# A change to a kernel

A Trainium2 kernel in Tile for eight cores. Each change is traced through the code before it is run; then its result is given, and at the end why.

## The inputs

From the reference program:

~~~python
kernel_name = 'mk_cond_resid_d4_seqx_r4_5e9815'
~~~

The reference program's inputs, by name, type and shape, before any split over the cores:

~~~text
x: bfloat16 [64, 64, 256]
cond_1024: bfloat16 [64, 256]
L0_cond_Wx: bfloat16 [256, 256]
L0_cond_Wh: bfloat16 [256, 256]
L0_cond_b: bfloat16 [256]
L1_cond_WQ_w: bfloat16 [256, 1024]
L1_cond_WQ_b: bfloat16 [1024]
L1_cond_WK_w: bfloat16 [256, 1024]
L1_cond_WK_b: bfloat16 [1024]
L1_cond_WV_w: bfloat16 [256, 1024]
L1_cond_WV_b: bfloat16 [1024]
L1_cond_WO_w: bfloat16 [1024, 256]
L1_cond_WO_b: bfloat16 [256]
L2_cond_Wx: bfloat16 [256, 1024]
L2_cond_Wh: bfloat16 [256, 1024]
L2_cond_b: bfloat16 [1024]
L3_cond_Wx: bfloat16 [256, 256]
L3_cond_Wh: bfloat16 [256, 256]
L3_cond_b: bfloat16 [256]
~~~

## The kernel

This version passes the check below. Parts that the changes do not touch are left out, as marked.

~~~python
import bisect
from concourse import mybir
from concourse.masks import make_identity
F = mybir.dt.float32
B = mybir.dt.bfloat16
AF = mybir.ActivationFunctionType
OP = mybir.AluOpType
AX = mybir.AxisListType
ET = mybir.EngineType
T = 64
NB = 8
ABLK = [(8 * i, 8 * i + 8) for i in range(8)]
OBLK = [(0, 16), (16, 32), (32, 48), (48, 56), (56, 60), (60, 62), (62, 63), (63, 64)]
S3 = [0, 4, 8, 16, 24, 32, 40, 48, 52, 56, 58, 60, 61, 62, 63, 64]
LAT = {("P", "A"): .178, ("P", "D"): .178, ("A", "P"): .175, ("A", "D"): .153, ("A", "A"): .2, ("A", "G"): .18,
       ("D", "P"): .15, ("D", "A"): .137, ("D", "D"): .132, ("D", "G"): .17, ("G", "P"): .2, ("G", "D"): .2,
       ("G", "A"): .2, ("G", "G"): .2, ("P", "P"): 0.0, ("P", "G"): .2}
class Plan:
    def __init__(self, nbank):
        self.busy = {e: [] for e in "PADG"}
        self.wr = {}
        self.rd = {}
        self.xb = {}
        self.banks = [[] for _ in range(nbank)]
        self.ops = []
        self.log = None
    def ready(self, key, t):
        self.wr[key] = (t, None)
    def when(self, eng, dur, r=(), w=(), x=None, after=0.0, pad=0.0):
        lat = lambda e: 0.0 if e is None else LAT[(e, eng)] + (pad if e != eng or eng in "AD" else 0.0)
        t = after
        for k in r:
            if k in self.wr:
                e, en = self.wr[k]
                t = max(t, e + lat(en))
        for k in w:
            if k in self.wr:
                e, en = self.wr[k]
                t = max(t, e + (lat(en) if en != eng else 0.0))
            for en, e in self.rd.get(k, {}).items():
                t = max(t, e + (lat(en) if en != eng else 0.0))
        return self.fit(eng, t, dur, x)
    def op(self, eng, dur, fn, r=(), w=(), x=None, after=0.0, pad=0.0):
        t = self.when(eng, dur, r, w, x, after, pad)
        e = t + dur
        iv = self.busy[eng]
        bisect.insort(iv, (t, e))
        undo = [(iv, (t, e))]
        if x:
            lst = self.xb.setdefault(x, [])
            ent = (t, e, eng)
            bisect.insort(lst, ent)
            undo.append((lst, ent))
        sav = []
        for k in r:
            d = self.rd.setdefault(k, {})
            sav.append((d, eng, d.get(eng)))
            d[eng] = max(d.get(eng, 0.0), e)
        sw = []
        for k in w:
            sw.append((k, self.wr.get(k), self.rd.get(k)))
            self.wr[k] = (e, eng)
            self.rd[k] = {}
        rec = (t, len(self.ops), fn)
        self.ops.append(rec)
        if self.log is not None:
            self.log.append((undo, sav, sw))
        return t, e
    def fit(self, eng, t, dur, x):
        iv = self.busy[eng]
        while True:
            i = max(bisect.bisect_right(iv, (t, 1e9)) - 1, 0)
            while i < len(iv):
                s, e = iv[i]
                if e <= t:
                    i += 1
                elif s >= t + dur:
                    break
                else:
                    t = e
                    i += 1
            if not x:
                return t
            bump = None
            for s, e, en in self.xb.get(x, ()):
                if en == eng:
                    continue
                if t < e + LAT[(en, eng)] and t + dur + LAT[(eng, en)] > s:
                    bump = max(bump or 0.0, e + LAT[(en, eng)])
            if bump is None:
                return t
            t = bump
# ... lines 93 to 127 left out
PEC = [.000834]
def tp(n, cols):
    return n * max(.0272, cols * PEC[0] + .0025)
def ta(n, psum=True):
    return (.053 if psum else .095) + n * .000833
def td(n, fast=False):
    return .07 + n * (.00053 if fast else .00105)
def tg(n):
    return .09 + n * .0022
def input_shard_spec():
    s = ("core_a", "core_b", "hbm")
    return {"x": (s, None, None), "cond_1024": (s, None)}
def kernel(tc, ins, outs):
# ... lines 141 to 143 left out
    P = Plan(4)
    PEC[0] = .000834
    def mm(o, l, r, start=False):
        return pe.matmul(o, l, r, start=start, stop=True, skip_group_check=True)
    with (
        tc.tile_pool(name="cst", bufs=1) as cst,
        tc.psum_pool(name="pp", bufs=1) as pp,
    ):
        def sb(name, shape, dt):
            return cst.tile(shape, dt, name=name)
        every = [sb(f"every{b}", [128, 8, 256], B) for b in range(len(OBLK))]
        with tc.collective(replica_groups=[list(range(8))], shared_outs=[e[0:(b - a) * NB] for e, (a, b) in zip(every, OBLK)],
                           sems=len(OBLK)) as cc:
            BA = pp.tile([128, 4, 16 * NB], F, name="BA")
            BB = pp.tile([128, 4, 16 * NB], F, name="BB")
            GFO = pp.tile([128, 4, 16 * NB], F, name="GFO")
            CT = pp.tile([128, 2, 64], F, name="CT")
            AT = [pp.tile([128, 512], F, name=f"at{i}") for i in range(4)]
            b0 = sb("b0", [2, 128], B)
# ... lines 163 to 166 left out
            xv = ins["x"].rearrange("n (b t) d -> b t n d", b=4)
            def bload(eng, dst, nm):
                eng.dma_start(out=dst, in_=ins[nm].rearrange("(c p) -> c p", p=128))
            def xload(b):
                sp.dma_start(out=xr[:, b, :], in_=xv[b])
            def wload(eng, name, k, m):
                w = sb("w_" + name, [128, k, m], B)
                eng.dma_start(out=w[:], in_=ins[name].rearrange("(k p) m -> p k m", p=128))
                return w
# ... lines 176 to 180 left out
            I = sb("I", [128, 128], B)
            E2 = sb("E2", [128, 32], B)
            Kb = sb("Kb", [128, 8, T + 2, NB], B)
# ... lines 184 to 186 left out
            maskf = sb("maskf", [128, 8], F)
            mt = sb("mt", [128, 16, 8], F)
            Sel = sb("Sel", [128, 24, 2, 64], B)
            avx = sb("avx", [128, 8 * 130], B)
            H0, H2, H3 = (sb(n, [128, 2, T, 6, NB], B) for n in ("H0", "H2", "H3"))
            zz = sb("zz", [128, 512], B)
            with tc.manual_schedule():
                dve.memset(zz[:], 0.0)
                dve.memset(warm[:], 0.0)
                for _ in range(7):
                    mm(GFO[:], zz[:, 0:128], zz[:], start=True)
                make_identity(nc, I[:])
                W0x = wload(act, "L0_cond_Wx", 2, 256)
                W0h = wload(act, "L0_cond_Wh", 2, 256)
                bload(act, brow[boff["L3_cond_b"]:boff["L3_cond_b"] + 2, :], "L3_cond_b")
                act.activation(warm[:], warm[:], AF.Sigmoid)
                xload(0)
# ... lines 204 to 208 left out
                WK = wload(sp, "L1_cond_WK_w", 2, 1024)
                WQ = wload(sp, "L1_cond_WQ_w", 2, 1024)
                WV = wload(sp, "L1_cond_WV_w", 2, 1024)
                WO = wload(sp, "L1_cond_WO_w", 8, 256)
# ... lines 213 to 237 left out
            xT = sb("xT", [128, 2, T, NB], B)
            b0T = sb("b0T", [128, 2], B)
            bT = sb("bT", [128, 36], B)
            bF = sb("bF", [128, 36], F)
            cT = sb("cT", [128, 2, NB], B)
            X1, X2, X3, X4 = (sb(n, [128, 2, T, NB], B) for n in ("X1", "X2", "X3", "X4"))
            akx = sb("akx", [128, 8, NB, 2], B)
            Y = sb("Y", [128, 256], B)
            def two(name, shape, dt):
                return [sb(f"{name}{i}", shape, dt) for i in range(2)]
            Q_ = two("Q", [128, 8, 128], B)
            prod_ = two("prod", [128, 3, 8, 128], B)
            V_ = two("V", [128, 3, 8, 128], B)
            att_ = two("att", [128, 8, 128], B)
            SS_ = two("SS", [128, 4, 16], F)
            sm_ = two("sm", [128, NB, 16], F)
            mx_ = two("mx", [128, 16], F)
            sd_ = two("sd", [128, 4, 16], F)
            e1_ = two("e1", [128, 4, 16], F)
            e2_ = two("e2", [128, 4, 16], F)
            su_ = two("su", [128, 16], F)
            pT_ = two("pT", [128, 128], B)
            pax_ = two("pax", [128, NB, 16], B)
            PA_ = two("PA", [128, 128], B)
            gf_ = two("gf", [128, 2, 8], F)
            go_ = two("go", [128, 2, 8], F)
            xo_ = [sb(f"xo{b}", [128, 256], B) for b in range(len(OBLK))]
            for k, t in [("x0", 2.7), ("c", 3.4), ("b0", 4.2), ("W0x", 3.4), ("W0h", 4.1), ("b", 5.4), ("WK", 7.4), ("WQ", 9.0),
                         ("WV", 10.5), ("WO", 12.1), ("x1", 12.3), ("W2x", 13.9), ("W2h", 15.5), ("x2", 15.7), ("x3", 15.9), ("W3x", 16.3),
                         ("W3h", 16.7), ("I", 1.9), ("Sel", 9.7), ("mt", 4.2), ("avx", 10.7)]:
                P.ready(k, t)
            def bcast(t, off, n, w):
                return t[:, off:off + n].unsqueeze(2).broadcast_to([128, n, w])
            def at_group(steps, pad=.05):
                def place(t):
                    fill, s, e, last = [], None, 0.0, {}
                    for eng, dur, fn, r, w in steps:
                        aft = t
                        for en, x in last.items():
                            aft = max(aft, x + (LAT[(en, eng[0])] + pad if en == "P" and eng != "P" else 0.0))
                        if len(eng) > 1:
                            ends = [P.when(g, d, r, w, None, aft, pad) + d for g, d in zip(eng, dur)]
                            i = 0 if ends[0] <= ends[1] + .1 else 1
                            eng, dur, fn = eng[i], dur[i], fn[i]
                        a, b = P.op(eng, dur, (lambda fn=fn, fill=fill: fn(AT[fill[0]])), r, w, after=aft, pad=pad)
                        last[eng] = b
                        s = a if s is None else min(s, a)
                        e = max(e, b)
                    return s - .02, e + .2, fill
                P.group(place)
            def keys(nm, ts, *rest):
                return [(nm, t) + rest for t in ts]
            def xtrans(b):
                def f1(bk):
                    for c in range(2):
                        mm(bk[:, c * 128:(c + 1) * 128], xr[:, b, c * 128:(c + 1) * 128], I[:], start=(c == 0))
                def f2(bk):
                    dve.tensor_copy(xT[:, :, b * 16:(b + 1) * 16, :], bk[:, 0:256].rearrange("p (c t n) -> p c t n", c=2, n=NB))
                at_group([("P", .14, f1, [f"x{b}", "I"], []), ("D", td(256), f2, [], keys("xT", range(b * 16, b * 16 + 16)))])
            def rows_T(src, k, dst, key, dkey, nch=1):
                def f1(bk):
                    for c in range(nch):
                        mm(bk[:, c * k:(c + 1) * k], src[:, c * 128:(c + 1) * 128], I[0:k, 0:k], start=(c == 0))
                def f2(bk):
                    dve.tensor_copy(dst, bk[:, 0:nch * k])
                at_group([("P", .06, f1, [key, "I"], []), ("D", td(nch * k), f2, [], [dkey])])
            rows_T(crow, 8, cT[:].rearrange("p c n -> p (c n)"), "c", "cT", 2)
            xtrans(0)
            rows_T(b0, 2, b0T[:], "b0", "b0T")
            def ring(Pt, c0, nch, size, t0, t1):
                s = (t0 % size) * NB
                return Pt[:, c0:c0 + nch, s:s + (t1 - t0) * NB]
            def rkeys(R, ts):
                return [(R[4], t % R[2]) for t in ts]
            def reseed(R, bt, off, bk, t0, t1):
                Pt, c0, size, nch, nm = R
                P.op("D", td(nch * 8 * (t1 - t0)),
                     lambda: dve.tensor_copy(ring(Pt, c0, nch, size, t0, t1), bcast(bt, off, nch, (t1 - t0) * NB)),
                     [bk], rkeys(R, range(t0, t1)), x=nm[0], pad=.03)
            def proj(R, W, wk_, col, X, xk, t0, t1, coff=0):
                Pt, c0, size, _, nm = R
                def f():
                    for m in range(2):
                        for k in range(2):
                            mm(ring(Pt, c0 + coff + m, 1, size, t0, t1), W[:, k, col + m * 128:col + (m + 1) * 128], X[:, k, t0:t1, :])
                P.op("P", tp(4, (t1 - t0) * 8), f, [wk_] + keys(xk, range(t0, t1)), rkeys(R, range(t0, t1)), x=nm[0], pad=.03)
            def rec(R, W, wk_, col, Hs, hk, t, coff=0, pad=0.0, wide=6):
                Pt, c0, size, _, nm = R
                def f():
                    for m in range(2):
                        c = c0 + coff + m
                        e = (c * size + t % size + 1) * NB
                        n = 1 if t == 0 else min(wide, e // NB)
                        o = Pt[:].rearrange("p c w -> p (c w)")[:, e - n * NB:e]
                        for k in range(2):
                            mm(o, W[:, k, col + m * 128:col + (m + 1) * 128],
                               cT[:, k, :] if t == 0 else Hs[:, k, t - 1, 6 - n:6, :])
                P.op("P", tp(4, 8 * wide), f, [wk_, "cT" if t == 0 else (hk, t - 1), (hk, "z", t // 8), (nm, t % size)], [(nm, t % size, coff)], x=nm[0], pad=pad)
            R0 = (BA, 0, 16, 2, ("BA", 0))
            R3 = (BB, 0, 16, 2, ("BB", 0))
            RF = (GFO, 0, 16, 4, ("GFO", 0))
            RI = (BA, 2, 16, 2, ("BA", 2))
            RG = (BB, 2, 16, 2, ("BB", 2))
            def seed(R, bt, off, bk, start):
                Pt, c0, size, n, nm = R
                s_, _ = P.op("P", tp(1, n * 128), lambda: mm(Pt[:, c0:c0 + n, :], I[:], bcast(bt, off, n, 128), start=start),
                     [bk, "I"] + ([] if start else [nm[0]]), rkeys(R, range(16)) + ([nm[0]] if start else []), x=nm[0])
                if Pt is GFO:
                    P.gfo = [s_]
            l0n = [0]
            def l0_until(t):
                while l0n[0] <= min(t, T - 1):
# ... lines 350 to 352 left out
                    if s % 8 == 0:
                        if s >= 16:
                            reseed(R0, b0T, 0, "b0T", s, s + 8)
                        proj(R0, W0x, "W0x", 0, xT, "xT", s, s + 8)
                    rec(R0, W0h, "W0h", 0, H0, "H0", s, wide=4 if s < 9 else 6)
                    P.op("A", ta(16), lambda s=s: act.activation(H0[:, :, s, 5, :], ring(BA, 0, 2, 16, s, s + 1), AF.Tanh),
                         [(("BA", 0), s % 16, 0)], [("H0", s), (("BA", 0), s % 16)], x="BA")
                    l0n[0] += 1
            def cond_proj(W, wk_, nm, readers):
                def f(bk):
                    mm(bk[:, 0:64], I[:], bcast(bT, boff[nm], 8, NB), start=True)
                    for c in range(8):
                        for k in range(2):
                            mm(bk[:, c * 8:c * 8 + 8], W[:, k, c * 128:(c + 1) * 128], cT[:, k, :])
                at_group([("P", tp(17, 8), f, [wk_, "bT", "cT", "I"], [])] + readers)
            def a_setup_k():
                cond_proj(WK, "WK", "L1_cond_WK_b", [
                    ("D", td(128), lambda bk: dve.tensor_tensor(
                        akx[:].rearrange("p c n g -> p (c n) g"), bk[:, 0:64].unsqueeze(2).broadcast_to([128, 64, 2]),
                        E2[:, 0:2].unsqueeze(1).broadcast_to([128, 64, 2]), OP.mult), [], ["akx"])])
            def a_setup_v():
                def cp(bk, g):
                    q = slice(g * 64, (g + 1) * 64)
                    dst = avx[q, :].rearrange("p (c x) -> p c x", x=130)[:, :, 0:128].rearrange("p c (n h) -> p c n h", h=16)[:, :, :, g]
                    act.activation(dst, bk[q, 0:64].rearrange("p (c n) -> p c n", n=NB), AF.Copy)
                cond_proj(WV, "WV", "L1_cond_WV_b", [
                    ("A", ta(64), lambda bk, g=g: cp(bk, g), [], ["avx"]) for g in range(2)])
                at_group([("P", tp(1, 256), lambda bk, c=c: mm(bk[:, 0:256], avx[:, c * 128:(c + 1) * 128], WO[:, c, :], start=(c == 0)),
                           ["avx", "WO"], []) for c in range(8)] + [
                          ("A", ta(256), lambda bk: act.activation(Y[:], bk[:, 0:256], AF.Copy), [], ["Y"])])
            def attn_block(b):
                t0, t1 = ABLK[b]
                nt = t1 - t0
                CB = nt * NB
                R = slice(0, CB)
# ... lines 388 to 391 left out
                cg = 32 // nt
                early = b < 2
                slack = -.2 if early else .6
                pb = nt <= 8
                Q, prod, V, att, p = Q_[z], prod_[z], V_[z], att_[z], pbuf[z]
                SS, sm, mx, sd, e1, e2, su = (q[z][R] for q in (SS_, sm_, mx_, sd_, e1_, e2_, su_))
                pT, pax, PA = pT_[z], pax_[z][R], PA_[z]
                mk = maskf[R].unsqueeze(2).broadcast_to([CB, NB, 16])
                def tn(ap):
                    return ap.rearrange("p c (t n) -> p c t n", n=NB)
                def vec(n, fast, f, r, w, pd=.04):
                    dD, dG = td(n, fast), tg(n)
                    eD = P.when("D", dD, r, w, None, 0.0, pd) + dD
                    eG = P.when("G", dG, r, w, None, 0.0, pd) + dG
                    if eG <= eD + slack:
                        P.op("G", dG, lambda: f(pool), r, w, pad=pd)
                    else:
                        P.op("D", dD, lambda: f(dve), r, w, pad=pd)
                vec(2 * kw, True, lambda e: e.tensor_tensor(X1[:, :, k0:k1, :], xT[:, :, k0:k1, :], H0[:, :, k0:k1, 5, :], OP.add),
                    keys("xT", range(k0, k1)) + keys("H0", range(k0, k1)), keys("X1", range(k0, k1)))
                for c0 in range(0, 8, cg):
                    cs = range(c0, c0 + cg)
                    sl = slice(c0, c0 + cg)
                    for isk in (True, False):
# ... lines 416 to 419 left out
                        if pb:
                            def f0(bk, bo=bo, wd=wd, c0=c0):
                                mm(bk[:, 0:cg * wd], I[:], bcast(bT, boff[bo] + c0, cg, wd), start=True)
                            steps = [("P", tp(1, cg * wd), f0, xk if b else xk[:3], [])]
                        else:
                            steps = []
                        for i, c in enumerate(cs):
                            def f1(bk, i=i, c=c, W=W, ta_=ta_, tb_=tb_, wd=wd):
                                for k in range(2):
                                    mm(bk[:, i * wd:(i + 1) * wd], W[:, k, c * 128:(c + 1) * 128], X1[:, k, ta_:tb_, :],
                                       start=(not pb and i == 0 and k == 0))
                            steps.append(("P", tp(2, wd), f1, xk, []))
                        if pb:
                            def f2(bk, isk=isk, ta_=ta_, tb_=tb_, wd=wd, sl=sl):
                                dst = Kb[:, sl, ta_ + 1:tb_ + 1, :] if isk else tn(Q[:, sl, R])
                                act.activation(dst, bk[:, 0:cg * wd].rearrange("p (c t n) -> p c t n", c=cg, n=NB), AF.Copy)
                            def f3(bk, isk=isk, ta_=ta_, tb_=tb_, wd=wd, sl=sl):
                                dst = Kb[:, sl, ta_ + 1:tb_ + 1, :] if isk else tn(Q[:, sl, R])
                                dve.tensor_copy(dst, bk[:, 0:cg * wd].rearrange("p (c t n) -> p c t n", c=cg, n=NB))
                            steps.append(("AD", (ta(cg * wd), td(cg * wd)), (f2, f3), [], sum(wks, [])))
                        else:
                            for i, c in enumerate(cs):
                                def f2(bk, i=i, c=c, isk=isk, ta_=ta_, tb_=tb_, wd=wd, bo=bo):
                                    dst = Kb[:, c, ta_ + 1:tb_ + 1, :] if isk else Q[:, c, R].rearrange("p (t n) -> p t n", n=NB)
                                    act.activation(dst, bk[:, i * wd:(i + 1) * wd].rearrange("p (t n) -> p t n", n=NB), AF.Identity,
                                                   bias=bF[:, boff[bo] + c:boff[bo] + c + 1])
                                def f3(bk, i=i, c=c, isk=isk, ta_=ta_, tb_=tb_, wd=wd, bo=bo):
                                    dst = Kb[:, c, ta_ + 1:tb_ + 1, :] if isk else Q[:, c, R].rearrange("p (t n) -> p t n", n=NB)
                                    dve.tensor_scalar(dst, bk[:, i * wd:(i + 1) * wd].rearrange("p (t n) -> p t n", n=NB),
                                                      bF[:, boff[bo] + c:boff[bo] + c + 1], None, OP.add)
                                steps.append(("AD", (ta(wd) + .095, td(wd)), (f2, f3), ["bF"], wks[i]))
                        at_group(steps)
                    for j in range(3):
                        vec(cg * CB, True, lambda e, j=j, sl=sl: e.tensor_tensor(
                            tn(prod[:, j, sl, R]), tn(Q[:, sl, R]), Kb[:, sl, t0 + j:t1 + j, :], OP.mult),
                            [("Q", z, c) for c in cs] + [("K", c, t) for c in cs for t in range(t0 + j - 1, t1 + j - 1)],
                            [("prod", z, j, c) for c in cs])
                if b == 0:
                    a_setup_k()
                def fs(bk, j, cs):
                    Sa = bk[R, 128:256].rearrange("p (n h) -> p n h", n=NB)
                    for c in cs:
                        if j == 3:
                            mm(Sa[:, :, 2 * c:2 * c + 2], Q[:, c, R], akx[:, c, :, :], start=(c == 0))
                        else:
                            mm(bk[R, 16 * j + 2 * c:16 * j + 2 * c + 32], prod[:, j, c, R], E2[:])
                allp = [("prod", z, j, c) for j in range(3) for c in range(8)]
                steps = [("P", tp(4, 8), lambda bk, j=j, c0=c0: fs(bk, j, range(c0, c0 + 4)),
                          ["akx"] + [("Q", z, c) for c in range(8)] + ([] if early else allp)
                          if j == 3 else [("prod", z, j, c) for c in range(c0, c0 + 4)], [])
                         for j in (3, 0, 1, 2) for c0 in (0, 4)]
                steps += [("D", td(128), lambda bk: dve.tensor_tensor(sm, bk[R, 128:256].rearrange("p (n h) -> p n h", n=NB), mk, OP.mult),
                           ["maskf"], [("sm", z)]),
                          ("A", ta(48), lambda bk: act.activation(SS[:, 0:3, :], bk[R, 0:48].rearrange("p (j h) -> p j h", j=3), AF.Copy),
                           [], [("SS", z)])]
                at_group(steps)
                def D(n, f, r, w):
                    P.op("D", td(n), f, [(k, z) for k in r], [(k, z) for k in w], pad=.03)
                D(128, lambda: dve.tensor_reduce(SS[:, 3, :], sm.rearrange("p n h -> p h n"), AX.X, OP.add), ["sm"], ["SS3"])
                D(64, lambda: dve.tensor_reduce(mx, SS.rearrange("p j h -> p h j"), AX.X, OP.max), ["SS", "SS3"], ["mx"])
                D(64, lambda: dve.tensor_tensor(sd, SS, mx.unsqueeze(1).broadcast_to([CB, 4, 16]), OP.subtract), ["SS", "SS3", "mx"], ["sd"])
                P.op("A", ta(64, False), lambda: act.activation(e2, sd, AF.Sigmoid, scale=-1.0), [("sd", z)], [("e2", z)], pad=.03)
                P.op("D", .48, lambda: dve.reciprocal(e1, e2), [("e2", z)], [("e1", z)], pad=.03)
                D(64, lambda: dve.tensor_reduce(su, e1.rearrange("p j h -> p h j"), AX.X, OP.add), ["e1"], ["su"])
                D(16, lambda: dve.tensor_scalar(su, su, -4.0, None, OP.add), ["su"], ["su"])
                P.op("D", .18, lambda: dve.reciprocal(su, su), [("su", z)], [("su", z)], pad=.03)
                D(64, lambda: dve.scalar_tensor_tensor(p[R, 0:64].rearrange("p (j h) -> p j h", j=4), e1, -1.0,
                                                       su.unsqueeze(1).broadcast_to([CB, 4, 16]), OP.add, OP.mult), ["e1", "su"], ["p"])
                at_group([("P", .04, lambda bk: mm(bk[0:128, R], p[R, :], I[R, R], start=True), [("p", z), "I"], []),
                          ("D", td(CB), lambda bk: dve.tensor_copy(pT[:, R], bk[0:128, R]), [], [("pT", z)])])
                for c0 in range(0, 8, cg):
                    cs = range(c0, c0 + cg)
                    sl = slice(c0, c0 + cg)
                    for j in range(3):
                        def f1(bk, j=j, cs=cs):
                            for i, c in enumerate(cs):
                                mm(bk[:, i * CB:(i + 1) * CB], Sel[:, j * 8 + c, :, :].rearrange("p g d -> p (g d)"), pT[:, R], start=(i == 0))
                        def f2(bk, j=j, sl=sl):
                            dve.tensor_tensor(tn(V[:, j, sl, R]), bk[:, 0:cg * CB].rearrange("p (c t n) -> p c t n", c=cg, n=NB),
                                              Kb[:, sl, t0 + j:t1 + j, :], OP.mult)
                        at_group([("P", tp(cg, CB), f1, ["Sel", ("pT", z)], []),
                                  ("D", td(cg * CB), f2, [("K", c, t) for c in cs for t in range(t0 + j - 1, t1 + j - 1)],
                                   [("V", z, j, c) for c in cs])])
                        if j == 0 or nt == 4:
                            continue
                        a, akey = (V[:, 0], ("V", z, 0)) if j == 1 else (att, ("att", z))
                        vec(cg * CB, True, lambda e, a=a, j=j, sl=sl: e.tensor_tensor(att[:, sl, R], a[:, sl, R], V[:, j, sl, R], OP.add),
                            [akey + (c,) for c in cs] + [("V", z, j, c) for c in cs], [("att", z, c) for c in cs])
                vec(128, False, lambda e: e.tensor_tensor(pax, p[R, 48:64].unsqueeze(1).broadcast_to([CB, NB, 16]), mk, OP.mult),
                    [("p", z), "maskf"], [("pax", z)])
# ... lines 510 to 513 left out
                def fo(bk, c):
                    for m in range(2):
                        mm(bk[:, m * CB:(m + 1) * CB], WO[:, c, m * 128:(m + 1) * 128], att[:, c, R], start=(c == 0 and m == 0))
                def fo2(bk):
                    for m in range(2):
                        mm(bk[:, m * CB:(m + 1) * CB], Y[:, m * 128:(m + 1) * 128], PA[:, R])
                if nt == 4:
                    def fov(bk, j, cs):
                        for c in cs:
                            for m in range(2):
                                mm(bk[:, m * CB:(m + 1) * CB], WO[:, c, m * 128:(m + 1) * 128], V[:, j, c, R], start=(j == 0 and c == 0 and m == 0))
                    steps = [("P", tp(8, CB), lambda bk, j=j, c0=c0: fov(bk, j, range(c0, c0 + 4)),
                              ["WO"] + [("V", z, j, c) for c in range(c0, c0 + 4)], []) for j in range(3) for c0 in (0, 4)]
# ... lines 527 to 531 left out
                    def fx(bk, m=m):
                        dve.scalar_tensor_tensor(X2[:, m, t0:t1, :], bk[:, m * CB:(m + 1) * CB].rearrange("p (t n) -> p t n", n=NB),
                                                 bF[:, boff["L1_cond_WO_b"] + m:boff["L1_cond_WO_b"] + m + 1], X1[:, m, t0:t1, :], OP.add, OP.add)
# ... lines 535 to 551 left out
            def un(ap):
                return ap.rearrange("p (c n) -> p c n", c=2)
            def l2_step(t):
# ... lines 555 to 557 left out
                c_old = CT[:, 1 - z, 0:32].rearrange("p (u s) -> p u s", s=2)
                tcn = CT[:, z, 32:48]
                def gate(R, col, coff, fn, w):
                    nm = R[4]
                    rec(R, W2h, "W2h", col, H2, "H2", t, coff=coff, wide=6 if t < 50 else 4)
                    P.op("A", ta(16), fn, [(nm, t % R[2], coff)], w + [(nm, t % R[2], "x", coff)], x=nm[0])
                    for k in ([(nm, t % R[2])] if not (R is RF and coff == 0) else []):
                        P.rd.setdefault(k, {})["A"] = max(P.rd.get(k, {}).get("A", 0.0), P.wr[(nm, t % R[2], "x", coff)][0])
                gate(RF, 256, 0, lambda: act.activation(gf[:], ring(GFO, 0, 2, 16, t, t + 1), AF.Sigmoid), [("gf", z)])
                if t > 0:
                    P.op("D", td(16), lambda: dve.tensor_tensor(E[:, :, 1], gf[:].rearrange("p c n -> p (c n)"), c_old[:, :, 1], OP.mult),
                         [("gf", z), ("c", 1 - z)], [("fc", z)])
                gate(RI, 0, 0, lambda: act.activation(un(D[:, :, 1]), ring(BA, 2, 2, 16, t, t + 1), AF.Sigmoid), [("gi", z)])
                gate(RG, 768, 0, lambda: act.activation(un(E[:, :, 0]), ring(BB, 2, 2, 16, t, t + 1), AF.Tanh), [("gg", z)])
                gate(RF, 512, 2, lambda: act.activation(go[:], ring(GFO, 2, 2, 16, t, t + 1), AF.Sigmoid), [("go", z)])
                aft = P.wr[("fc", z)][0] + .206 if t > 0 else 0.0
                P.op("D", .116, lambda: dve.tensor_tensor_scan(CT[:, z, 0:32], D[:].rearrange("p u s -> p (u s)"),
                                                             E[:].rearrange("p u s -> p (u s)"), 0.0, OP.mult, OP.add),
                     [("gi", z), ("gg", z), ("fc", z)], [("c", z)], after=aft)
                P.op("A", ta(16), lambda: act.activation(tcn, c_new[:, :, 1], AF.Tanh), [("c", z)], [("tc", z)])
                return P.op("D", td(16), lambda: dve.tensor_tensor(H2[:, :, t, 5, :], go[:], un(tcn), OP.mult),
                            [("go", z), ("tc", z)], [("H2", t)])[0]
            def l3_proj(t0, t1):
                late = t1 > 52
                n = 16 * (t1 - t0)
                P.op("D" if late else "G", td(n, True) if late else tg(n),
                     lambda: (dve if late else pool).tensor_tensor(X3[:, :, t0:t1, :], X2[:, :, t0:t1, :], H2[:, :, t0:t1, 5, :], OP.add),
                     keys("X2", range(t0, t1)) + keys("H2", range(t0, t1)), keys("X3", range(t0, t1)), pad=.03)
                if t0 >= 16:
                    reseed(R3, bT, boff["L3_cond_b"], "bT", t0, t1)
                proj(R3, W3x, "W3x", 0, X3, "X3", t0, t1)
            def l3_step(t):
                rec(R3, W3h, "W3h", 0, H3, "H3", t, pad=.03, wide=6 if t < 44 else 4)
                P.op("A", ta(16), lambda: act.activation(H3[:, :, t, 5, :], ring(BB, 0, 2, 16, t, t + 1), AF.Tanh),
                     [(("BB", 0), t % 16, 0)], [("H3", t), (("BB", 0), t % 16)], x="BB", pad=.03)
            def out_block(b):
# ... lines 594 to 598 left out
                P.op("D" if late else "G", td(2 * n, True) if late else tg(2 * n),
                     lambda: (dve if late else pool).tensor_tensor(X4[:, :, t0:t1, :], X3[:, :, t0:t1, :], H3[:, :, t0:t1, 5, :], OP.add),
                     keys("X3", ts) + keys("H3", ts), keys("X4", ts), pad=.03)
                def f1(bk):
                    for c in range(2):
                        mm(bk[0:n, c * 128:(c + 1) * 128], X4[:, c, t0:t1, :].rearrange("p t n -> p (t n)"), I[:], start=(c == 0))
                at_group([("P", .14, f1, keys("X4", ts) + ["I"], []),
                          ("D", td(256), lambda bk: dve.tensor_copy(xo[0:n], bk[0:n, 0:256]), [], [("xo", b)])], pad=.03)
                P.op("G", .3, lambda: cc.remote_dma_broadcast_einops(every[b][0:n], xo[0:n], remote_sem=cc.sems[b], repeat="R p f -> S p R f"),
                     [("xo", b)], [], pad=.05)
            def zeros(h, hk, a, b, eng):
                for u in range(a, b):
                    n = 8 * (u + 1)
                    P.op(eng, .7, lambda u=u, n=n: (dve if eng == "D" else pool).memset(h[:, :, 8 * u:n, 0:5, :], 0.0),
                         [], [(hk, "z", u)], after=10.7 if eng == "G" else 0.0)
            l0_until(ABLK[0][1])
            rows_T(brow, 36, bT[:], "b", "bT")
            P.op("D", td(36, True), lambda: dve.tensor_copy(bF[:], bT[:]), ["bT"], ["bF"])
# ... lines 617 to 619 left out
            P.op("D", .16, lambda: dve.tensor_reduce(maskf[:], mt[:].rearrange("p t n -> p n t"), AX.X, OP.max), ["mt"], ["maskf"])
# ... lines 621 to 623 left out
            for b, (t0, t1) in enumerate(ABLK):
# ... lines 625 to 642 left out
                while s3i < len(S3) - 1 and S3[s3i + 1] <= lim:
# ... lines 644 to 648 left out
                            ob += 1
                    s3i += 1
            hi = min(P.gfo)
            t = 4.3
            while True:
                t = P.fit("P", t, .24, None)
                if t + .24 > hi:
                    break
                P.op("P", .24, lambda: mm(GFO[:, 0:2, :], zz[:, 0:128], zz[:, 0:256], start=True), after=t)
                t += .3
            with tc.manual_schedule(engines={ET.PE, ET.Activation, ET.DVE, ET.Pool}):
                for _, _, fn in sorted(P.ops, key=lambda q: (q[0], q[1])):
                    fn()
            ov = out.rearrange("(r n) t d -> r t n d", n=NB)
            ot = out.rearrange("(r n) t d -> t n r d", n=NB)
            for b, (a, e) in enumerate(OBLK):
                R = slice(0, (e - a) * NB)
# ... lines 666 to 673 left out
~~~

## The check

Each version is built for the chip and then run in the instruction-level simulator with its race detector on. The run must end, and the outputs must be finite and agree with the reference within bounds. A version can fail by a data race, a semaphore race, a deadlock, NaN or inf, wrong values, a read of memory that it has not written, or a refusal by the build. The simulator fills memory that was never written with NaN and refuses most reads of bytes that still belong to an earlier tile. Tile gives a tile its slot at its first write; tiles of one tag take their slots in the order in which the code first writes them, while other ready work may be reordered; a deadlock over slots is found when the kernel is built.

## Change 1, to the kernel above

~~~diff
--- before.py
+++ after.py
@@ -40,12 +40,12 @@
             for en, e in self.rd.get(k, {}).items():
                 t = max(t, e + (lat(en) if en != eng else 0.0))
         return self.fit(eng, t, dur, x)
-    def op(self, eng, dur, fn, r=(), w=(), x=None, after=0.0, pad=0.0):
+    def op(self, eng, dur, fn, r=(), w=(), x=None, after=0.0, pad=0.0, guard=0.0):
         t = self.when(eng, dur, r, w, x, after, pad)
         e = t + dur
         iv = self.busy[eng]
-        bisect.insort(iv, (t, e))
-        undo = [(iv, (t, e))]
+        bisect.insort(iv, (t - guard, e))
+        undo = [(iv, (t - guard, e))]
         if x:
             lst = self.xb.setdefault(x, [])
             ent = (t, e, eng)
@@ -193,7 +193,7 @@
             with tc.manual_schedule():
                 dve.memset(zz[:], 0.0)
                 dve.memset(warm[:], 0.0)
-                for _ in range(7):
+                for _ in range(4):
                     mm(GFO[:], zz[:, 0:128], zz[:], start=True)
                 make_identity(nc, I[:])
                 W0x = wload(act, "L0_cond_Wx", 2, 256)
@@ -241,16 +241,14 @@
             bF = sb("bF", [128, 36], F)
             cT = sb("cT", [128, 2, NB], B)
             X1, X2, X3, X4 = (sb(n, [128, 2, T, NB], B) for n in ("X1", "X2", "X3", "X4"))
-            akx = sb("akx", [128, 8, NB, 2], B)
+            akT = sb("akT", [128, 8, NB], B)
             Y = sb("Y", [128, 256], B)
             def two(name, shape, dt):
                 return [sb(f"{name}{i}", shape, dt) for i in range(2)]
             Q_ = two("Q", [128, 8, 128], B)
-            prod_ = two("prod", [128, 3, 8, 128], B)
+            prod_ = two("prod", [128, 4, 8, 128], B)
             V_ = two("V", [128, 3, 8, 128], B)
             att_ = two("att", [128, 8, 128], B)
-            SS_ = two("SS", [128, 4, 16], F)
-            sm_ = two("sm", [128, NB, 16], F)
             mx_ = two("mx", [128, 16], F)
             sd_ = two("sd", [128, 4, 16], F)
             e1_ = two("e1", [128, 4, 16], F)
@@ -262,7 +260,7 @@
             gf_ = two("gf", [128, 2, 8], F)
             go_ = two("go", [128, 2, 8], F)
             xo_ = [sb(f"xo{b}", [128, 256], B) for b in range(len(OBLK))]
-            for k, t in [("x0", 2.7), ("c", 3.4), ("b0", 4.2), ("W0x", 3.4), ("W0h", 4.1), ("b", 5.4), ("WK", 7.4), ("WQ", 9.0),
+            for k, t in [("x0", 2.7), ("c", 3.4), ("b0", 4.2), ("W0x", 3.4), ("W0h", 4.1), ("b", 7.2), ("WK", 7.4), ("WQ", 9.0),
                          ("WV", 10.5), ("WO", 12.1), ("x1", 12.3), ("W2x", 13.9), ("W2h", 15.5), ("x2", 15.7), ("x3", 15.9), ("W3x", 16.3),
                          ("W3h", 16.7), ("I", 1.9), ("Sel", 9.7), ("mt", 4.2), ("avx", 10.7)]:
                 P.ready(k, t)
@@ -311,17 +309,18 @@
                 return [(R[4], t % R[2]) for t in ts]
             def reseed(R, bt, off, bk, t0, t1):
                 Pt, c0, size, nch, nm = R
-                P.op("D", td(nch * 8 * (t1 - t0)),
-                     lambda: dve.tensor_copy(ring(Pt, c0, nch, size, t0, t1), bcast(bt, off, nch, (t1 - t0) * NB)),
-                     [bk], rkeys(R, range(t0, t1)), x=nm[0], pad=.03)
+                for c in range(0, nch, 2):
+                    P.op("D", td(16 * (t1 - t0)),
+                         lambda c=c: dve.tensor_copy(ring(Pt, c0 + c, 2, size, t0, t1), bcast(bt, off + c, 2, (t1 - t0) * NB)),
+                         [bk], [(nm, t % size, "s", c) for t in range(t0, t1)] + rkeys(R, range(t0, t1)), x=nm[0], pad=.03)
             def proj(R, W, wk_, col, X, xk, t0, t1, coff=0):
                 Pt, c0, size, _, nm = R
-                def f():
-                    for m in range(2):
-                        for k in range(2):
-                            mm(ring(Pt, c0 + coff + m, 1, size, t0, t1), W[:, k, col + m * 128:col + (m + 1) * 128], X[:, k, t0:t1, :])
-                P.op("P", tp(4, (t1 - t0) * 8), f, [wk_] + keys(xk, range(t0, t1)), rkeys(R, range(t0, t1)), x=nm[0], pad=.03)
-            def rec(R, W, wk_, col, Hs, hk, t, coff=0, pad=0.0, wide=6):
+                def f(m):
+                    for k in range(2):
+                        mm(ring(Pt, c0 + coff + m, 1, size, t0, t1), W[:, k, col + m * 128:col + (m + 1) * 128], X[:, k, t0:t1, :])
+                for m in range(2):
+                    P.op("P", tp(2, (t1 - t0) * 8), lambda m=m: f(m), [wk_] + keys(xk, range(t0, t1)), rkeys(R, range(t0, t1)), x=nm[0], pad=.03)
+            def rec(R, W, wk_, col, Hs, hk, t, coff=0, pad=0.0, wide=6, guard=0.0):
                 Pt, c0, size, _, nm = R
                 def f():
                     for m in range(2):
@@ -332,7 +331,7 @@
                         for k in range(2):
                             mm(o, W[:, k, col + m * 128:col + (m + 1) * 128],
                                cT[:, k, :] if t == 0 else Hs[:, k, t - 1, 6 - n:6, :])
-                P.op("P", tp(4, 8 * wide), f, [wk_, "cT" if t == 0 else (hk, t - 1), (hk, "z", t // 8), (nm, t % size)], [(nm, t % size, coff)], x=nm[0], pad=pad)
+                P.op("P", tp(4, 8 * wide), f, [wk_, "cT" if t == 0 else (hk, t - 1), (hk, "z", t // 8), (nm, t % size)], [(nm, t % size, coff)], x=nm[0], pad=pad, guard=guard)
             R0 = (BA, 0, 16, 2, ("BA", 0))
             R3 = (BB, 0, 16, 2, ("BB", 0))
             RF = (GFO, 0, 16, 4, ("GFO", 0))
@@ -341,7 +340,8 @@
             def seed(R, bt, off, bk, start):
                 Pt, c0, size, n, nm = R
                 s_, _ = P.op("P", tp(1, n * 128), lambda: mm(Pt[:, c0:c0 + n, :], I[:], bcast(bt, off, n, 128), start=start),
-                     [bk, "I"] + ([] if start else [nm[0]]), rkeys(R, range(16)) + ([nm[0]] if start else []), x=nm[0])
+                     [bk, "I"] + ([] if start else [nm[0]]), rkeys(R, range(16)) + ([nm[0]] if start else []), x=nm[0],
+                             after=0.0 if R is R0 else 19.0)
                 if Pt is GFO:
                     P.gfo = [s_]
             l0n = [0]
@@ -359,17 +359,17 @@
                          [(("BA", 0), s % 16, 0)], [("H0", s), (("BA", 0), s % 16)], x="BA")
                     l0n[0] += 1
             def cond_proj(W, wk_, nm, readers):
-                def f(bk):
-                    mm(bk[:, 0:64], I[:], bcast(bT, boff[nm], 8, NB), start=True)
-                    for c in range(8):
+                def f(bk, c0):
+                    if c0 == 0:
+                        mm(bk[:, 0:64], I[:], bcast(bT, boff[nm], 8, NB), start=True)
+                    for c in range(c0, c0 + 2):
                         for k in range(2):
                             mm(bk[:, c * 8:c * 8 + 8], W[:, k, c * 128:(c + 1) * 128], cT[:, k, :])
-                at_group([("P", tp(17, 8), f, [wk_, "bT", "cT", "I"], [])] + readers)
+                at_group([("P", tp(4, 8) + (tp(1, 64) if c0 == 0 else 0), lambda bk, c0=c0: f(bk, c0), [wk_, "bT", "cT", "I"], [])
+                          for c0 in range(0, 8, 2)] + readers)
             def a_setup_k():
                 cond_proj(WK, "WK", "L1_cond_WK_b", [
-                    ("D", td(128), lambda bk: dve.tensor_tensor(
-                        akx[:].rearrange("p c n g -> p (c n) g"), bk[:, 0:64].unsqueeze(2).broadcast_to([128, 64, 2]),
-                        E2[:, 0:2].unsqueeze(1).broadcast_to([128, 64, 2]), OP.mult), [], ["akx"])])
+                    ("D", td(64), lambda bk: dve.tensor_copy(akT[:].rearrange("p c n -> p (c n)"), bk[:, 0:64]), [], ["akT"])])
             def a_setup_v():
                 def cp(bk, g):
                     q = slice(g * 64, (g + 1) * 64)
@@ -394,7 +394,7 @@
                 slack = -.2 if early else .6
                 pb = nt <= 8
                 Q, prod, V, att, p = Q_[z], prod_[z], V_[z], att_[z], pbuf[z]
-                SS, sm, mx, sd, e1, e2, su = (q[z][R] for q in (SS_, sm_, mx_, sd_, e1_, e2_, su_))
+                mx, sd, e1, e2, su = (q[z][R] for q in (mx_, sd_, e1_, e2_, su_))
                 pT, pax, PA = pT_[z], pax_[z][R], PA_[z]
                 mk = maskf[R].unsqueeze(2).broadcast_to([CB, NB, 16])
                 def tn(ap):
@@ -449,35 +449,28 @@
                                                       bF[:, boff[bo] + c:boff[bo] + c + 1], None, OP.add)
                                 steps.append(("AD", (ta(wd) + .095, td(wd)), (f2, f3), ["bF"], wks[i]))
                         at_group(steps)
-                    for j in range(3):
-                        vec(cg * CB, True, lambda e, j=j, sl=sl: e.tensor_tensor(
-                            tn(prod[:, j, sl, R]), tn(Q[:, sl, R]), Kb[:, sl, t0 + j:t1 + j, :], OP.mult),
-                            [("Q", z, c) for c in cs] + [("K", c, t) for c in cs for t in range(t0 + j - 1, t1 + j - 1)],
-                            [("prod", z, j, c) for c in cs])
-                if b == 0:
-                    a_setup_k()
+                    if b == 0 and c0 == 0:
+                        a_setup_k()
+                    for j in (3, 0, 1, 2):
+                        def fp(e, j=j, sl=sl):
+                            o = akT[:, sl, :].unsqueeze(2).broadcast_to([128, cg, nt, NB]) if j == 3 else Kb[:, sl, t0 + j:t1 + j, :]
+                            e.tensor_tensor(tn(prod[:, j, sl, R]), tn(Q[:, sl, R]), o, OP.mult)
+                        vec(cg * CB, True, fp, [("Q", z, c) for c in cs] + (["akT"] if j == 3 else [
+                            ("K", c, t) for c in cs for t in range(t0 + j - 1, t1 + j - 1)]), [("prod", z, j, c) for c in cs])
                 def fs(bk, j, cs):
-                    Sa = bk[R, 128:256].rearrange("p (n h) -> p n h", n=NB)
                     for c in cs:
-                        if j == 3:
-                            mm(Sa[:, :, 2 * c:2 * c + 2], Q[:, c, R], akx[:, c, :, :], start=(c == 0))
-                        else:
-                            mm(bk[R, 16 * j + 2 * c:16 * j + 2 * c + 32], prod[:, j, c, R], E2[:])
-                allp = [("prod", z, j, c) for j in range(3) for c in range(8)]
-                steps = [("P", tp(4, 8), lambda bk, j=j, c0=c0: fs(bk, j, range(c0, c0 + 4)),
-                          ["akx"] + [("Q", z, c) for c in range(8)] + ([] if early else allp)
-                          if j == 3 else [("prod", z, j, c) for c in range(c0, c0 + 4)], [])
+                        mm(bk[R, 16 * j + 2 * c:16 * j + 2 * c + 32], prod[:, j, c, R], E2[:], start=(j == 3 and c == 0))
+                allp = [("prod", z, j, c) for j in range(4) for c in range(8)]
+                steps = [("P", tp(4, 32), lambda bk, j=j, c0=c0: fs(bk, j, range(c0, c0 + 4)),
+                          allp if not early and j == 3 and c0 == 0 else [("prod", z, j, c) for c in range(c0, c0 + 4)], [])
                          for j in (3, 0, 1, 2) for c0 in (0, 4)]
-                steps += [("D", td(128), lambda bk: dve.tensor_tensor(sm, bk[R, 128:256].rearrange("p (n h) -> p n h", n=NB), mk, OP.mult),
-                           ["maskf"], [("sm", z)]),
-                          ("A", ta(48), lambda bk: act.activation(SS[:, 0:3, :], bk[R, 0:48].rearrange("p (j h) -> p j h", j=3), AF.Copy),
-                           [], [("SS", z)])]
+                S4 = lambda bk: bk[R, 0:64].rearrange("p (j h) -> p j h", j=4)
+                steps += [("D", td(64) + .06, lambda bk: dve.tensor_reduce(mx, S4(bk).rearrange("p j h -> p h j"), AX.X, OP.max), [], [("mx", z)]),
+                          ("D", td(64) + .06, lambda bk: dve.tensor_tensor(sd, S4(bk), mx.unsqueeze(1).broadcast_to([CB, 4, 16]), OP.subtract),
+                           [("mx", z)], [("sd", z)])]
                 at_group(steps)
                 def D(n, f, r, w):
                     P.op("D", td(n), f, [(k, z) for k in r], [(k, z) for k in w], pad=.03)
-                D(128, lambda: dve.tensor_reduce(SS[:, 3, :], sm.rearrange("p n h -> p h n"), AX.X, OP.add), ["sm"], ["SS3"])
-                D(64, lambda: dve.tensor_reduce(mx, SS.rearrange("p j h -> p h j"), AX.X, OP.max), ["SS", "SS3"], ["mx"])
-                D(64, lambda: dve.tensor_tensor(sd, SS, mx.unsqueeze(1).broadcast_to([CB, 4, 16]), OP.subtract), ["SS", "SS3", "mx"], ["sd"])
                 P.op("A", ta(64, False), lambda: act.activation(e2, sd, AF.Sigmoid, scale=-1.0), [("sd", z)], [("e2", z)], pad=.03)
                 P.op("D", .48, lambda: dve.reciprocal(e1, e2), [("e2", z)], [("e1", z)], pad=.03)
                 D(64, lambda: dve.tensor_reduce(su, e1.rearrange("p j h -> p h j"), AX.X, OP.add), ["e1"], ["su"])
@@ -500,7 +493,7 @@
                         at_group([("P", tp(cg, CB), f1, ["Sel", ("pT", z)], []),
                                   ("D", td(cg * CB), f2, [("K", c, t) for c in cs for t in range(t0 + j - 1, t1 + j - 1)],
                                    [("V", z, j, c) for c in cs])])
-                        if j == 0 or nt == 4:
+                        if j == 0 or b == 0:
                             continue
                         a, akey = (V[:, 0], ("V", z, 0)) if j == 1 else (att, ("att", z))
                         vec(cg * CB, True, lambda e, a=a, j=j, sl=sl: e.tensor_tensor(att[:, sl, R], a[:, sl, R], V[:, j, sl, R], OP.add),
@@ -517,7 +510,7 @@
                 def fo2(bk):
                     for m in range(2):
                         mm(bk[:, m * CB:(m + 1) * CB], Y[:, m * 128:(m + 1) * 128], PA[:, R])
-                if nt == 4:
+                if b == 0:
                     def fov(bk, j, cs):
                         for c in cs:
                             for m in range(2):
@@ -559,7 +552,7 @@
                 tcn = CT[:, z, 32:48]
                 def gate(R, col, coff, fn, w):
                     nm = R[4]
-                    rec(R, W2h, "W2h", col, H2, "H2", t, coff=coff, wide=6 if t < 50 else 4)
+                    rec(R, W2h, "W2h", col, H2, "H2", t, coff=coff, wide=6 if t < 50 else 4, guard=.05 if R is RF and coff == 0 else 0.0)
                     P.op("A", ta(16), fn, [(nm, t % R[2], coff)], w + [(nm, t % R[2], "x", coff)], x=nm[0])
                     for k in ([(nm, t % R[2])] if not (R is RF and coff == 0) else []):
                         P.rd.setdefault(k, {})["A"] = max(P.rd.get(k, {}).get("A", 0.0), P.wr[(nm, t % R[2], "x", coff)][0])
@@ -583,8 +576,8 @@
                 P.op("D" if late else "G", td(n, True) if late else tg(n),
                      lambda: (dve if late else pool).tensor_tensor(X3[:, :, t0:t1, :], X2[:, :, t0:t1, :], H2[:, :, t0:t1, 5, :], OP.add),
                      keys("X2", range(t0, t1)) + keys("H2", range(t0, t1)), keys("X3", range(t0, t1)), pad=.03)
-                if t0 >= 16:
-                    reseed(R3, bT, boff["L3_cond_b"], "bT", t0, t1)
+                if t0 >= 16 and t0 % 8 == 0:
+                    reseed(R3, bT, boff["L3_cond_b"], "bT", t0, t0 + 8)
                 proj(R3, W3x, "W3x", 0, X3, "X3", t0, t1)
             def l3_step(t):
                 rec(R3, W3h, "W3h", 0, H3, "H3", t, pad=.03, wide=6 if t < 44 else 4)
@@ -602,10 +595,13 @@
                 def f1(bk):
                     for c in range(2):
                         mm(bk[0:n, c * 128:(c + 1) * 128], X4[:, c, t0:t1, :].rearrange("p t n -> p (t n)"), I[:], start=(c == 0))
-                at_group([("P", .14, f1, keys("X4", ts) + ["I"], []),
-                          ("D", td(256), lambda bk: dve.tensor_copy(xo[0:n], bk[0:n, 0:256]), [], [("xo", b)])], pad=.03)
+                cps = [("D", td(256), lambda bk: dve.tensor_copy(xo[0:n], bk[0:n, 0:256]), [], [("xo", b)])]
+                if late:
+                    cps = [("D", td(128), lambda bk: dve.tensor_copy(xo[0:n, 0:128], bk[0:n, 0:128]), [], [("xo", b)]),
+                           ("A", ta(128), lambda bk: act.activation(xo[0:n, 128:256], bk[0:n, 128:256], AF.Copy), [], [("xo2", b)])]
+                at_group([("P", .14, f1, keys("X4", ts) + ["I"], [])] + cps, pad=.03)
                 P.op("G", .3, lambda: cc.remote_dma_broadcast_einops(every[b][0:n], xo[0:n], remote_sem=cc.sems[b], repeat="R p f -> S p R f"),
-                     [("xo", b)], [], pad=.05)
+                     [("xo", b), ("xo2", b)], [], pad=.05)
             def zeros(h, hk, a, b, eng):
                 for u in range(a, b):
                     n = 8 * (u + 1)
@@ -649,13 +645,13 @@
                             ob += 1
                     s3i += 1
             hi = min(P.gfo)
-            t = 4.3
+            t = 2.4
             while True:
-                t = P.fit("P", t, .24, None)
-                if t + .24 > hi:
+                t = P.fit("P", t, .13, None)
+                if t + .13 > hi:
                     break
-                P.op("P", .24, lambda: mm(GFO[:, 0:2, :], zz[:, 0:128], zz[:, 0:256], start=True), after=t)
-                t += .3
+                P.op("P", .11, lambda: mm(GFO[:, 0, :], zz[:, 0:128], zz[:, 0:128], start=True), after=t)
+                t += .11
             with tc.manual_schedule(engines={ET.PE, ET.Activation, ET.DVE, ET.Pool}):
                 for _, _, fn in sorted(P.ops, key=lambda q: (q[0], q[1])):
                     fn()
~~~

### Trace

1. Hunks in order.
   - `Plan.op` gains `guard`, widening the busy interval.
   - Warm-up matmuls on GFO go from 7 to 4.
   - `akx` becomes `akT` [128,8,8]; `prod_` grows to four j; `SS_` and `sm_` go; "b" ready time becomes 7.2.
   - `reseed` is split by chunk pairs and `proj` by m; `rec` takes a guard.
   - `seed` gets `after=19.0` except for R0.
   - `cond_proj` is split into four PE steps.
   - `attn_block` scores: j=3 becomes a product, and max and subtract read PSUM directly.
   - `nt == 4` becomes `b == 0`, twice.
   - `l3_proj` reseeds eight slots at multiples of 8.
   - `out_block` splits late copies over D and A, with key `xo2`.
   - Fillers on GFO become 128 columns, from 2.4.

2. `guard`. Could a guarded interval break ordering? `bisect.insort(iv, (t - guard, e))` may sort before a short neighbour that starts inside the guard, and `fit` could then miss it and overlap two PE ops in planned time. The emission order is `sorted(P.ops, key=lambda q: (q[0], q[1]))`, and `when` still puts every consumer's start at or after its producer's end. Overlap costs only planned time. `undo` stores the same widened tuple, so removal matches.

3. `reseed` on RF, nch=4: c=0 and c=2. The first op writes `rkeys`, which waits for A's reads, then sets `self.rd[k] = {}`. Does the second op lose that WAR? It finds `wr[k] = (e, "D")` and so starts no earlier than the first op's end. `ring(Pt, c0 + c, 2, ...)` covers chunks 0-1 and 2-3; the bias is `off + c`. R0, RI and R3 have nch=2, so one op each. `lambda c=c` binds properly.

4. `proj`. The halves m=0 and m=1 both write `rkeys`. A later `rec` reads `(nm, t % size)`, whose last writer is m=1, so it follows both halves. Neither half has start, so bits set by the seed make both add. Closed.

5. `seed` at 19. Does something touch BB, GFO or the RI columns earlier? The calls are partly in omitted lines, so their place is not guessed. What is printed: a seed writes `rkeys(R, range(16))`, and `rec` and `proj` read or write those keys, so ops planned after a seed start after it. In BA the R0 seed has `after=0.0`. If the RI seed has start False, it reads key "BA" and lands on chunks 2 and 3. The Trainium skill's PSUM page says a matmul without `first_mm` overwrites where the bit is clear; a start over the bank clears it. `rec`'s wide form reaches backwards only: `[:, e - n * NB:e]`. R0 at c=1 therefore never enters chunk 2, and RI at c=2, t=1 adds zeros into chunk 1, whose bits the R0 seed set. The delay does not alter that.

6. Fillers. `hi = min(P.gfo)` is the RF seed's start, now at least 19. The loop breaks once `t + .13 > hi`, so every filler sorts before the seed. `zz[:, 0:128]` is [128,128] and `GFO[:, 0, :]` has 128 columns. Could a filler leave garbage? It writes 0 with start=True, so the seed overwrites, clears or adds to 0. Four warm-up matmuls instead of seven also hold only zeros, and nothing printed reads them.

7. `cond_proj`. Four steps c0=0,2,4,6; only c0=0 issues the start over columns 0:64. In `at_group` the step start is at least `last["P"]`, so c0=0 comes first. Columns reach 56..63 for c=7. In `a_setup_k`, D copies bk[:,0:64] into the 64-element `akT`.

8. First use of `akT`. For b=0, `a_setup_k()` runs at c0=0, before the products are planned, and products list "akT" among their reads. Later blocks find it written. Shapes: cg = 32//8 = 4, CB=64; `akT[:, sl, :]` is [128,4,8], broadcast to [128,4,8,8], matching `tn(prod[:, 3, sl, R])`. All operands are in SBUF, so pool is legal too.

9. Is the j=3 score the same number? Before, Q·akx gave all eight n, and the mask kept n of the row. Now row (t,n) multiplies akT[c,n] directly, then E2 sums heads. `akx` had already been multiplied by `E2[:, 0:2]`, so any factor in E2 is still applied once. One bf16 rounding moves to the product, as for the other j.

10. PSUM columns. j=3, c=0 with start writes 48..79; c=7 writes 62..93. j=0, c=0 then writes 0..31 on clear bits; j=1 starts at 16 and j=2, c=7 writes 46..77, onto j=3's columns. Does that damage them? Each matmul is an add of E2's columns 2..31 there. The former j=0 and j=1 matmuls overlapped the next j in the same way and the scores passed, which requires those columns to be zero. Every one of columns 0..63 is written after the start. Only the first matmul clears, and the steps are PE-ordered. The 64 rows cover two full quadrants.

11. Direct readers. `tensor_reduce(mx, S4(bk)...)` has one PSUM input; the subtract has PSUM plus SBUF `mx`. The VectorE limit of one PSUM tensor input holds. D's second step is planned after `("mx", z)`. Sigmoid reads `sd` by key. Column 48:64 is j=3, which is what `p[R, 48:64]` in `pax` expects.

12. `b == 0` branch. With every ABLK of length 8, this branch was dead and now runs once. `att` is skipped by `if j == 0 or b == 0`; `fov` reads V for j 0..2, c 0..7, m 0..1, with start only at (0,0,0); m=1 columns 64..127 find clear bits. The sum over j equals the former att product. Keys `("V", z, j, c)` are written by the D steps, and PE reads are recorded, so block reuse waits. Lines 527-531 are omitted; their tail is not assumed.

13. `l3_proj`. S3 from 16: reseeds at 16,24,32,40 cover whole segments. At t0=48, slots 0..7 serve 48..55, so 52-56 needs none. At 56, slots 8..15 serve 56..63, covering 58,60,61,62,63. Could slots 4..7 still hold unread t=36..39? `l3_step` writes `(("BB", 0), t % 16)` on A, and the reseed lists those keys, so it waits on planned steps; those steps belong to the segment two before in `S3`. The calls sit in omitted lines 644-648.

14. `out_block`. Late: D copies columns 0:128, A 128:256, both reading one AT bank. Is this a same-bank collision? Different engines reading one bank × quadrant do collide by the PSUM page, but Tile orders same-bank accesses of two engines within one tensor. The broadcast reads both `xo` and `xo2`, so it is emitted after both writes and depends on the whole of `xo[0:n]`. For early blocks `xo2` is absent from `wr` and `when` skips it.

15. Space: `prod_` adds 4 KiB and removals return 1.6 KiB; growth is small.

16. Weighing. Scheduling changes keep key order; math changes agree. The riskiest new access is the 32-wide j=2 write over the j=3 columns 48..77, closed by E2's zero columns and `start=(j == 3 and c == 0)` issued first. The expectation is a run that ends with matching values; the residual risk lies in the omitted lines of the `b == 0` path and the seed calls.

Verdict before the run: it passes the check (chance of passing: 86 in 100).

### Result

The version passed the check.

## Why change 1 passed

A near version read memory that it had not written, or went out of bounds:

~~~text
concourse.bass_interp.WorkerFailure: Worker process crashed during simulation: 1 (exit code 1), 2 (exit code 1), 3 (exit code 1), 4 (exit code 1), 5 (exit code 1), 6 (exit code 1), 7 (exit code 1), 8 (exit code 1)
Worker 1 raised RuntimeError: Attempt to read data for sbuf tensor prod1_221 (id: 60) accessed memory that's uninitialized
(The other workers' errors are in this exception's `raised`, and on stderr.)
~~~

From that version to this one (the hunks that bear on the fault; 3 others are left out):

~~~diff
--- before.py
+++ after.py
@@ -463,5 +463,5 @@
                 allp = [("prod", z, j, c) for j in range(4) for c in range(8)]
                 steps = [("P", tp(4, 32), lambda bk, j=j, c0=c0: fs(bk, j, range(c0, c0 + 4)),
-                          ([] if early else allp) if j == 3 and c0 == 0 else [("prod", z, j, c) for c in range(c0, c0 + 4)], [])
+                          allp if not early and j == 3 and c0 == 0 else [("prod", z, j, c) for c in range(c0, c0 + 4)], [])
                          for j in (3, 0, 1, 2) for c0 in (0, 4)]
                 S4 = lambda bk: bk[R, 0:64].rearrange("p (j h) -> p j h", j=4)
~~~

The easiest place to break is the score group. Before the change, `fs` with j == 3 read `Q` and `akx`, and its step listed those keys, so adding nothing more for `early` blocks was safe. Now every j multiplies `prod[:, j, c, R]`, so the products that a PE step reads must be listed by that step or by an earlier one of its group. `P.op` takes its start from the keys in `r` and `w`, from `after`, from `x` where it is given, and from the engine's free time, and the functions are emitted by `sorted(P.ops, key=lambda q: (q[0], q[1]))`. A missing key lets a read be emitted before its writer.

The passing line is `allp if not early and j == 3 and c0 == 0 else [("prod", z, j, c) for c in range(c0, c0 + 4)]`. In an early block the first step gets its own four j=3 keys.

The near version wrote `([] if early else allp) if j == 3 and c0 == 0`. For b=0 and b=1 that step listed no reads, so no key in the plan held it behind the j=3 products. The message names `prod1_221`, read uninitialized. It names the tensor but not the instruction; in the printed code only `fs` reads `prod`, and only the first j=3 step of an early block listed none of the slices that it reads, so that step is the reader. That the block is b=1 rests on how `z` is set, which is not printed. The `guard` edits only move planned times.

The rule, that across groups only listed keys hold a read of `prod` behind its writer, comes from the code; the refusal of unwritten memory comes from the message.

On a chip. No chip run of this version is shown, and a pass in the simulator leaves that open.

The trace in hindsight. The forecast was right. One sentence is false, without effect on the verdict: step 9 says that a bf16 rounding moves to the product, but the copy into the bf16 `akT` still rounds as the write of `akx` did, so the product's rounding is added. The gap is in coverage: step 8 follows "akT" into the products, and step 10 tests columns and the start flag, but no step compares the key list of the `fs` steps with the `prod` slices that they read. That comparison decides the case. Step 16 gives the riskiest access as the j=2 write over columns 48..77; the near version's message and diff point to the j=3 read instead.

The recounts hold: columns 48..79, 62..93 and 46..77; `prod_` plus 4096 bytes against 1664 returned.

Steps 5, 12 and 13 left doubts on unprinted lines: the seed calls, the tail of the `b == 0` path and the step calls. The pass settles them for the simulator only.

To carry over. When a matmul's operand changes in a kernel whose emission order comes from hand-written read keys, check for each step, and for every conditional branch of its key list, that each slice it reads has its key listed, there or in an earlier step of its group, or has a writer that is otherwise emitted before it.
